# Attention tail: a second SBUF buffer for the next-to-last residual tile, with its output products moved earlier

A Trainium2 kernel in raw Bass, reviewed for correctness before it was run.

## The reference

~~~python
import numpy as np
import jax
import jax.numpy as jnp
def _softmax(x, axis=-1):
    return jax.nn.softmax(x, axis=axis)
def _gelu(x):
    return jax.nn.gelu(x, approximate=True)
def _silu(x):
    return jax.nn.silu(x)
def _sigmoid(x):
    return jax.nn.sigmoid(x)
def _layernorm(x, axis=-1, eps=1e-05):
    m = jnp.mean(x, axis=axis, keepdims=True)
    v = jnp.var(x, axis=axis, keepdims=True)
    return (x - m) / jnp.sqrt(v + eps)
def _scatter_add(tgt, idx, src, axis=0):
    return tgt.at[idx].add(src)
def _segment_sum(src, seg, n):
    return jax.ops.segment_sum(src, seg, n)
kernel_name = 'mk_macaron_d1_jaxref_r4_f77b80'
def setup_inputs(seed: int=0):
    np.random.seed(seed)
    _w = jnp.asarray
    def _L0_attn_setup():
        import jax, jax.numpy as jnp
        import numpy as np
        B, S, D = (4, 512, 256)
        KD, VD = (256, 256)
        key = jax.random.key(seed)
        ks = jax.random.split(key, 9)
        sc_in = 1.0 / np.sqrt(D)
        sc_v = 1.0 / np.sqrt(VD)
        return {'x': jax.random.normal(ks[0], (B, S, D), dtype=jnp.float32), 'Wq': jax.random.normal(ks[1], (KD, D), dtype=jnp.float32) * sc_in, 'bq': jax.random.normal(ks[2], (KD,), dtype=jnp.float32) * 0.01, 'Wk': jax.random.normal(ks[3], (KD, D), dtype=jnp.float32) * sc_in, 'bk': jax.random.normal(ks[4], (KD,), dtype=jnp.float32) * 0.01, 'Wv': jax.random.normal(ks[5], (VD, D), dtype=jnp.float32) * sc_in, 'bv': jax.random.normal(ks[6], (VD,), dtype=jnp.float32) * 0.01, 'Wo': jax.random.normal(ks[7], (D, VD), dtype=jnp.float32) * sc_v, 'bo': jax.random.normal(ks[8], (D,), dtype=jnp.float32) * 0.01}
    _L0_attn_in = _L0_attn_setup()
    def _L0_ffn_setup():
        import jax, jax.numpy as jnp
        import numpy as np
        B, S, D = (4, 512, 256)
        P = 9
        DM = D // 4
        EPS = 1e-05
        def _mix(x, mix_kernel):
            xp = jnp.pad(x, ((0, 0), (1, 1), (0, 0)))
            return mix_kernel[0] * xp[:, :-2] + mix_kernel[1] * xp[:, 1:-1] + mix_kernel[2] * xp[:, 2:]
        def _layernorm(h, gamma, beta):
            mu = jnp.mean(h, axis=-1, keepdims=True)
            var = jnp.var(h, axis=-1, keepdims=True)
            return (h - mu) * jax.lax.rsqrt(var + EPS) * gamma + beta
        key = jax.random.key(seed)
        ks = jax.random.split(key, 12)
        sc_in = 1.0 / np.sqrt(D)
        sc_mid = 1.0 / np.sqrt(DM)
        return {'x': jax.random.normal(ks[0], (B, S, D), dtype=jnp.float32), 'mix_kernel': jax.random.normal(ks[1], (3, D), dtype=jnp.float32) * 0.5, 'W1': jax.random.normal(ks[2], (P, D, DM), dtype=jnp.float32) * sc_in, 'b1': jnp.zeros((P, DM), dtype=jnp.float32), 'W2': jax.random.normal(ks[3], (P, DM, D), dtype=jnp.float32) * sc_mid, 'b2': jnp.zeros((P, D), dtype=jnp.float32), 'Wo1': jax.random.normal(ks[4], (D, DM), dtype=jnp.float32) * sc_in, 'bo1': jnp.zeros((DM,), dtype=jnp.float32), 'Wo2': jax.random.normal(ks[5], (DM, P), dtype=jnp.float32) * sc_mid, 'bo2': jnp.zeros((P,), dtype=jnp.float32), 'gamma': jnp.ones((D,), dtype=jnp.float32), 'beta': jnp.zeros((D,), dtype=jnp.float32)}
    _L0_ffn_in = _L0_ffn_setup()
    _d = {'L0_attn_x': _L0_attn_in['x'], 'L0_attn_Wq': _L0_attn_in['Wq'], 'L0_attn_bq': _L0_attn_in['bq'], 'L0_attn_Wk': _L0_attn_in['Wk'], 'L0_attn_bk': _L0_attn_in['bk'], 'L0_attn_Wv': _L0_attn_in['Wv'], 'L0_attn_bv': _L0_attn_in['bv'], 'L0_attn_Wo': _L0_attn_in['Wo'], 'L0_attn_bo': _L0_attn_in['bo'], 'L0_ffn_mix_kernel': _L0_ffn_in['mix_kernel'], 'L0_ffn_W1': _L0_ffn_in['W1'], 'L0_ffn_b1': _L0_ffn_in['b1'], 'L0_ffn_W2': _L0_ffn_in['W2'], 'L0_ffn_b2': _L0_ffn_in['b2'], 'L0_ffn_Wo1': _L0_ffn_in['Wo1'], 'L0_ffn_bo1': _L0_ffn_in['bo1'], 'L0_ffn_Wo2': _L0_ffn_in['Wo2'], 'L0_ffn_bo2': _L0_ffn_in['bo2'], 'L0_ffn_gamma': _L0_ffn_in['gamma'], 'L0_ffn_beta': _L0_ffn_in['beta']}
    _x0 = _d['L0_attn_x']
    _d['L0_attn_x'] = jax.random.normal(jax.random.fold_in(jax.random.key(seed), 1), (2, 4096, 256), dtype=_x0.dtype)
    del _x0
    return _d
def reference(L0_attn_x, L0_attn_Wq, L0_attn_bq, L0_attn_Wk, L0_attn_bk, L0_attn_Wv, L0_attn_bv, L0_attn_Wo, L0_attn_bo, L0_ffn_mix_kernel, L0_ffn_W1, L0_ffn_b1, L0_ffn_W2, L0_ffn_b2, L0_ffn_Wo1, L0_ffn_bo1, L0_ffn_Wo2, L0_ffn_bo2, L0_ffn_gamma, L0_ffn_beta):
    def _L0_attn_ref(x, Wq, bq, Wk, bk, Wv, bv, Wo, bo):
        import jax, jax.numpy as jnp
        import numpy as np
        B, S, D = (4, 512, 256)
        KD, VD = (256, 256)
        q = jnp.einsum('bsd,kd->bsk', x, Wq) + bq
        k = jnp.einsum('bsd,kd->bsk', x, Wk) + bk
        v = jnp.einsum('bsd,vd->bsv', x, Wv) + bv
        scores = jnp.einsum('bqk,bsk->bqs', q, k) / jnp.sqrt(jnp.float32(KD))
        sign_mask = jnp.sign(scores)
        sign_mask = sign_mask + (sign_mask == 0).astype(jnp.float32)
        seq = scores.shape[-1]
        causal = jnp.tril(jnp.ones((seq, seq), dtype=bool))
        masked = jnp.where(causal, scores * sign_mask, -jnp.inf)
        weights = jax.nn.softmax(masked, axis=2)
        out = jnp.einsum('bqs,bsv->bqv', weights, v)
        return jnp.einsum('bqv,dv->bqd', out, Wo) + bo
    def _L0_ffn_ref(x, mix_kernel, W1, b1, W2, b2, Wo1, bo1, Wo2, bo2, gamma, beta):
        import jax, jax.numpy as jnp
        import numpy as np
        B, S, D = (4, 512, 256)
        P = 9
        DM = D // 4
        EPS = 1e-05
        def _mix(x, mix_kernel):
            xp = jnp.pad(x, ((0, 0), (1, 1), (0, 0)))
            return mix_kernel[0] * xp[:, :-2] + mix_kernel[1] * xp[:, 1:-1] + mix_kernel[2] * xp[:, 2:]
        def _layernorm(h, gamma, beta):
            mu = jnp.mean(h, axis=-1, keepdims=True)
            var = jnp.var(h, axis=-1, keepdims=True)
            return (h - mu) * jax.lax.rsqrt(var + EPS) * gamma + beta
        x_mixed = _mix(x, mix_kernel)
        h = jnp.einsum('bsd,pdm->bspm', x_mixed, W1) + b1
        stacked_paths = jnp.einsum('bspm,pmd->bspd', h, W2) + b2
        scores = jnp.tanh(x_mixed @ Wo1 + bo1) @ Wo2 + bo2
        idx = jnp.argmax(scores, axis=-1)
        weights = jax.nn.one_hot(idx, P, dtype=stacked_paths.dtype)
        collapsed = jnp.einsum('bspd,bsp->bsd', stacked_paths, weights)
        return _layernorm(x + collapsed, gamma, beta)
    x = L0_attn_x
    x = x + 0.5 * _L0_ffn_ref(_layernorm(x, axis=-1), L0_ffn_mix_kernel, L0_ffn_W1, L0_ffn_b1, L0_ffn_W2, L0_ffn_b2, L0_ffn_Wo1, L0_ffn_bo1, L0_ffn_Wo2, L0_ffn_bo2, L0_ffn_gamma, L0_ffn_beta)
    x = x + _L0_attn_ref(_layernorm(x, axis=-1), L0_attn_Wq, L0_attn_bq, L0_attn_Wk, L0_attn_bk, L0_attn_Wv, L0_attn_bv, L0_attn_Wo, L0_attn_bo)
    x = x + 0.5 * _L0_ffn_ref(_layernorm(x, axis=-1), L0_ffn_mix_kernel, L0_ffn_W1, L0_ffn_b1, L0_ffn_W2, L0_ffn_b2, L0_ffn_Wo1, L0_ffn_bo1, L0_ffn_Wo2, L0_ffn_bo2, L0_ffn_gamma, L0_ffn_beta)
    return x
_drawn_inputs = setup_inputs
def setup_inputs(seed=0):
    import zlib
    import numpy as np
    out = dict(_drawn_inputs(seed))
    spreads = {'L0_ffn_b1': (0.0, 0.1),
     'L0_ffn_b2': (0.0, 0.1),
     'L0_ffn_bo1': (0.0, 0.1),
     'L0_ffn_bo2': (0.0, 0.1),
     'L0_ffn_gamma': (1.0, 0.2),
     'L0_ffn_beta': (0.0, 0.1)}
    factors = {'L0_attn_bq': 47.499, 'L0_attn_bk': 30.766, 'L0_attn_bv': 2.688, 'L0_attn_bo': 3.399}
    for name, (base, spread) in spreads.items():
        noise = np.random.default_rng([zlib.crc32(name.encode()), seed]).standard_normal(out[name].shape)
        drawn = base * np.exp(spread * noise) if base else spread * noise
        out[name] = jnp.asarray(drawn.astype(out[name].dtype))
    for name, factor in factors.items():
        out[name] = (out[name] * factor).astype(out[name].dtype)
    return out
~~~

## The kernel before

This version passed the check below.

Parts that the change does not touch are left out, as marked.

~~~python
import concourse.bass as bass
from concourse import mybir
from contextlib import ExitStack
F32 = mybir.dt.float32
F16 = mybir.dt.float16
ALU = mybir.AluOpType
ACT = mybir.ActivationFunctionType
AX = mybir.AxisListType
P = 128
B, S, D = 2, 4096, 256
NP, DM = 9, 64
DC = D // P
TT = 512
SUB = TT // P
NTT = B * S // TT
NT = S // TT
HC = (DM + NP * DM) // P
EPS = 1e-5
XS = 64.0
WS = 64.0
QS = 32.0
BETA = 1.0 / 16
P_LOG = 8.317766166719343
MASKED = -1e30
AHEAD = 5
SETS = 7
EARLY = 5
RING = 10
def macaron(nc, x, Wq, bq, Wk, bk, Wv, bv, Wo, bo, mix, W1, b1, W2, b2, Wo1, bo1, Wo2, bo2,
            gamma, beta, out):
    x1 = nc.dram_tensor("x1_scratch", (B, S, D), F32, kind="Internal").ap()
    x2 = nc.dram_tensor("x2_scratch", (B, S, D), F32, kind="Internal").ap()
    def tiles(a):
        return a.rearrange("b (t u p) d -> (b t) p u d", u=SUB, p=P)
    x_t, x1_t, x2_t, out_t = tiles(x), tiles(x1), tiles(x2), tiles(out)
    ctx = ExitStack()
    with ctx:
        def sb(name, shape, dt=F32):
            return ctx.enter_context(nc.sbuf_tensor(name, shape, dt))
        def sem(name):
            return ctx.enter_context(nc.semaphore(name))
# ... lines 42 to 56 left out
        NTC = S + 2
        nT = f1.take(DC * NTC)
        Ns = f1.take(SUB * D)
        N = R3[:, :]
# ... lines 61 to 71 left out
        bqkv_s = f2.take(8)
        off_s = f2.take(8)
        b1_s = f2.take(8)
        w1_s = f1.take(DC * HC * P)
        w2_s = f1.take(HC * D)
        X_AT = (RING * SUB * TT) - NT * SUB * D
        assert f1.at <= X_AT
        X = R1[:, X_AT:]
        y = f2.take(SUB * D)
        z = f2.take(SUB * D)
        xb = f2.take(SUB * D)
        a1, a2, a3 = Region(R1), Region(R2), Region(R3)
        ring = a1.take(RING * SUB * TT)
        KT_hi = a2.take(DC * S, F16)
        KT_lo = a2.take(DC * S, F16)
        KV_hi = a2.take(S // P * D, F16)
        KV_lo = a2.take(S // P * D, F16)
        q_hi = a3.take(2 * DC * TT, F16)
        q_lo = a3.take(2 * DC * TT, F16)
        pf = a3.take(2 * TT)
        p_hi = a3.take(SUB * TT, F16)
        p_lo = a3.take(SUB * TT, F16)
        U = a3.take(DC * TT)
        xr = a3.take(SUB * D)
        rows_in = [cols(X, i * SUB * D, SUB * D) for i in range(EARLY)]
        rows_in += [a3.take(SUB * D)] * (NT - EARLY)
        run_max = sb("run_max", [P, TT])
        max_row = sb("max_row", [P, TT])
        max_col = sb("max_col", [P, SUB])
        rden = sb("rden", [P, SUB])
        w1_hi = sb("w1_hi", [P, DC, HC * P], F16)
        w1_lo = sb("w1_lo", [P, DC, HC * P], F16)
        w2_hi = sb("w2_hi", [P, HC, D], F16)
        w2_lo = sb("w2_lo", [P, HC, D], F16)
        wqk_hi = sb("wqk_hi", [P, DC, D], F16)
        wqk_lo = sb("wqk_lo", [P, DC, D], F16)
        wvo = sb("wvo", [P, DC, D + 8])
        wo2 = sb("wo2", [DM + 1, NP])
        b1c = sb("b1c", [P, HC])
        bo1c = sb("bo1c", [DM, 1])
        kmix = sb("kmix", [P, DC, 3])
        gamma_b = sb("gamma_b", [P, D])
        beta_b = sb("beta_b", [P, D])
        bo_b = sb("bo_b", [P, D])
        ident = sb("ident", [P, P])
        ident16 = sb("ident16", [P, P], F16)
        tri = sb("tri", [P, P])
        expand = sb("expand", [NP, HC, P], F16)
        prio = sb("prio", [P, SUB, NP])
        half = sb("half", [P, SUB])
        th = sb("th", [DM + 1, TT])
        oh = sb("oh", [P, SUB, NP], F16)
        oh_t = sb("oh_t", [NP, TT], F16)
# ... lines 125 to 136 left out
        PS = ctx.enter_context(nc.psum_tensor("PS", [P, 8, TT], F32))
        ps_h, ps_m, ps_o, ps_n = PS[:, 0:2, :], PS[:, 2:4, :], PS[:, 4:6, :], PS[:, 6, :]
        ps_route = PS[:, 7, 0:SUB * 16].rearrange("p (u e) -> p u e", u=SUB)[:, :, 0:NP]
        ps_oh = PS[:, 7, TT // 2:].bitcast(F16)
        ps_s, ps_u, ps_x = PS[:, 0:4, :], PS[:, 4:6, :], PS[:, 6:8, :]
        waited = sem("waited")
        weights_in, w2_cleared = sem("weights_in"), sem("w2_cleared")
# ... lines 144 to 161 left out
        o_psum, y_done, xb_done, x1_done, stored = (sem("o_psum"), sem("y_done"), sem("xb_done"), sem("x1_done"),
                                                    sem("stored"))
        a_hi, a_lo, aT_psum, aT_hi, aT_lo = sem("a_hi"), sem("a_lo"), sem("aT_psum"), sem("aT_hi"), sem("aT_lo")
        q_psum, q_hi_done, spare_free = sem("q_psum"), sem("q_hi_done"), [sem("spare_free0"), sem("spare_free1")]
        s_psum, abs_done, tri_done, max_done = sem("s_psum"), sem("abs_done"), sem("tri_done"), sem("max_done")
# ... lines 167 to 173 left out
        a_rows = [sem(f"a_rows{i}") for i in range(EARLY)]
        xr_in, x2_done, x2_stored = sem("xr_in"), sem("x2_done"), sem("x2_stored")
        block = ctx.enter_context(nc.Block())
        LOADS, ATTENTION_LOADS = 15, 8
        POOL_CONSTS = NP + 9
# ... lines 179 to 185 left out
        BLOCKS = SUB * NT * (NT + 1) // 2
# ... lines 187 to 198 left out
        SPARE = 2 * NT
        def has_next(j, n):
            return not isinstance(j, int) or j + n < NT
        KEYS = 3
# ... lines 203 to 206 left out
        SPARE_BANK = 6
# ... lines 208 to 214 left out
        def is_int(j, value):
            return isinstance(j, int) and j == value
        def rows4(a):
            return a.rearrange("p (u d) -> p u d", u=SUB)
        def dram_tile(a, i):
            return a[bass.ds(i, 1)].rearrange("a p u d -> p (a u) d")
        def over_steps(eng, step):
            for j in range(3):
                step(j)
            with eng.Fori(3, NT - 3) as j:
                step(j)
            for j in range(NT - 3, NT):
                step(j)
        def over_pairs(eng, j, pair):
# ... lines 229 to 231 left out
            if not is_int(j, 2):
                with eng.Fori(1, j - 1) as m:
                    pair(m)
        def over_turns(eng, turn):
            for t in range(-AHEAD, 1):
                turn(t)
            with eng.Fori(1, NTT - AHEAD) as t:
                turn(t)
            for t in range(NTT - AHEAD, NTT + 1):
                turn(t)
        FIRST_SET = 2
# ... lines 243 to 260 left out
        FOLD_STEPS = 4 + 2 * DC
# ... lines 262 to 264 left out
        def _(sp):
            def load(dst, src, columns=False):
                sp.dma_start(dst, src, allow_slow_non_contiguous=columns).then_inc(weights_in, 16)
            def load_weights():
                w1_v = w1_s.rearrange("p (c q m) -> p c q m", c=DC, m=DM)
# ... lines 270 to 275 left out
                w2_v = w2_s.rearrange("p (c d) -> p c d", c=HC)
                sp.wait_ge(w2_cleared, 1)
                load(w2_v[0:NP, 0, :], b2)
                load(w2_v[DM:P, 0, :], w2_f[0:DM, :])
# ... lines 280 to 288 left out
            def load_attention_weights():
                def load(dst, src, columns=False):
                    sp.dma_start(dst, src, allow_slow_non_contiguous=columns).then_inc(attention_weights_in, 16)
                for i, w in enumerate((Wq, Wk, Wv)):
                    load(wqkv_s[:, i * DC * D:(i + 1) * DC * D].rearrange("p (c d) -> p c d", c=DC),
# ... lines 294 to 298 left out
            def ffn(ph, src, dst):
                g0 = ph * NTT
                def load_rows(t):
                    at = cols(X, slot(t) * SUB * D, SUB * D)
                    if isinstance(t, int) and t <= AHEAD:
                        sp.dma_start(rows4(at), dram_tile(src, t)).then_inc(x_first[t], 16)
                        return
                    n = ph * (NTT - AHEAD - 1) + t - AHEAD - 1
                    if not is_int(n, 0):
                        wait_apart(sp, x_in, 16 * n)
                    sp.dma_start(rows4(at), dram_tile(src, t)).then_inc(x_in, 16)
                def store(t):
                    wait_apart(sp, x1_done, g0 + t + 2)
                    wait_apart(sp, stored, 16 * (g0 + t + NT))
                    sp.dma_start(dram_tile(dst, t), rows4(cols(N, slot(t) * SUB * D, SUB * D))).then_inc(stored, 16)
                for t in range(NT) if ph == 0 else range(EARLY, NT):
                    load_rows(t)
                    if t == 2 and ph == 0:
                        load_weights()
                if ph == 0:
                    load_attention_weights()
                else:
                    sp.wait_ge(x2_stored, 16 * NTT + 1)
                store(0)
                load_rows(NT)
                with sp.Fori(1, NTT - NT) as t:
                    store(t)
                    load_rows(t + NT)
                if ph == 0:
                    for t in range(EARLY):
                        store(NTT - NT + t)
                        load_first(x1_t, 0, [t])
                with sp.Fori(NTT - NT + (EARLY if ph == 0 else 0), NTT) as t:
                    store(t)
            def load_first(src, i, tiles):
                for t in tiles:
                    sp.dma_start(rows4(rows_in[t]), dram_tile(src, i + t)).then_inc(f_in[t], 16)
            def attention(b):
                def load_keys(t):
                    sp.dma_start(rows4(rows_in[t]), dram_tile(x1_t, b * NT + t)).then_inc(a_in, 16)
                def load_residual(j):
                    s = b * NT + j
                    sp.wait_ge(x2_stored, 16 * s + 1)
                    sp.dma_start(rows4(xr), dram_tile(x1_t, s)).then_inc(xr_in, 16)
                def store(j):
                    s = b * NT + j
                    sp.wait_ge(x2_done, SUB * s + SUB)
                    sp.dma_start(dram_tile(x2_t, s), rows4(xr)).then_inc(x2_stored, 16)
                sp.wait_ge(stored, 16 * (NTT + NT))
                load_keys(EARLY)
                load_residual(0)
                store(0)
                load_residual(1)
                for t in range(EARLY + 1, NT):
                    sp.wait_ge(aT_lo, DC * (b * NT + t) + DC)
                    sp.wait_ge(a_lo, b * NT + t)
                    load_keys(t)
                    store(t - EARLY)
                    load_residual(t - EARLY + 1)
                with sp.Fori(NT - EARLY, NT - 2) as j:
                    store(j)
                    load_residual(j + 1)
                first = (x1_t, (b + 1) * NT) if b + 1 < B else (x2_t, 0)
                sp.wait_ge(pv_done, blocks(sp, b, NT - 1, 0) + SUB)
                load_first(*first, range(EARLY - 1))
                store(NT - 2)
                load_residual(NT - 1)
                sp.wait_ge(pv_done, blocks(sp, b, NT - 1, 1) + SUB)
                load_first(*first, range(EARLY - 1, EARLY))
                store(NT - 1)
            sp.sem_inc(x2_stored, 1)
            sp.sem_inc(stored, 16 * NT)
            ffn(0, x_t, x1_t)
            for b in range(B):
                attention(b)
            ffn(1, x2_t, out_t)
            sp.wait_ge(stored, 16 * (2 * NTT + NT))
        @block.gpsimd
        def _(pool):
            g = nc.gpsimd
            g.memset(th[DM:DM + 1, :], 1.0).then_inc(pool_const, 1)
            pool.wait_ge(pool_const, 1)
            g.memset(ident[:, :], 0.0).then_inc(pool_const, 1)
            g.memset(tri[:, :], 0.0).then_inc(pool_const, 1)
            g.memset(expand[:, :, :], 1.0).then_inc(pool_const, 1)
            g.memset(half[:, :], -0.5).then_inc(pool_const, 1)
            for e in range(NP):
                g.memset(prio[:, :, e:e + 1], float(NP - e)).then_inc(pool_const, 1)
            pool.wait_ge(pool_const, NP + 5)
            g.affine_select(out=ident[:, :], in_=ident[:, :], compare_op=ALU.not_equal, fill=1.0,
                            base=0, pattern=[[-1, P]], channel_multiplier=1).then_inc(pool_const, 1)
            g.affine_select(out=tri[:, :], in_=tri[:, :], compare_op=ALU.is_ge, fill=MASKED,
                            base=0, pattern=[[1, P]], channel_multiplier=-1).then_inc(pool_const, 1)
# ... lines 392 to 410 left out
            def ffn(ph):
                g0 = ph * NTT
                def result(t):
                    pool.wait_ge(z_done, g0 + t + 1)
                    g.tensor_tensor(rows4(z), rows4(z), gamma_b[:, :].unsqueeze(1).to_broadcast([P, SUB, D]),
                                    ALU.mult).then_inc(r_mid, 1)
                    pool.wait_ge(r_mid, g0 + t + 1)
                    pool.wait_ge(xb_done, g0 + t + 1)
                    g.tensor_tensor(cols(N, slot(t) * SUB * D, SUB * D), z, xb, ALU.add).then_inc(x1_done, 1)
                def turn(t):
# ... lines 421 to 426 left out
                    if is_tile(t):
                        pool.wait_ge(x1_done, g0 + t + 1)
                        g.tensor_tensor(rows4(xb), rows4(cols(X, slot(t) * SUB * D, SUB * D)),
                                        beta_b[:, :].unsqueeze(1).to_broadcast([P, SUB, D]), ALU.add)\
                            .then_inc(xb_done, 1)
# ... lines 432 to 444 left out
            def attention(b):
# ... lines 446 to 452 left out
                def key_low(t):
                    pool.wait_ge(a_hi, b * NT + t + 1)
                    g.tensor_tensor(cols(KV_lo, t * SUB * D, SUB * D), rows_in[t], cols(KV_hi, t * SUB * D, SUB * D),
                                    ALU.subtract).then_inc(a_lo, 1)
                pool.wait_ge(x1_done, NTT + 1)
                pool.wait_ge(pv_done, b * BLOCKS + SUB)
# ... lines 459 to 472 left out
            ffn(0)
            with pool.Fori(0, B) as b:
                attention(b)
            attention_over(pool)
            ffn(1)
        @block.vector
        def _(dve):
# ... lines 480 to 531 left out
            dve.sem_inc(hm_done, 2)
            dve.sem_inc(aT_lo, DC)
            dve.sem_inc(plo_done, 2)
            dve.sem_inc(spare_free[0], 1)
# ... lines 536 to 550 left out
            def ffn(ph):
# ... lines 552 to 636 left out
                def turn(t):
                    second, choice, mix, normal = is_tile(t), is_tile(t + 1), is_tile(t + 2), is_tile(t - 1)
                    rows = is_tile(t + AHEAD) and not (ph == 1 and early(t + AHEAD))
                    if ph == 0 and is_int(t, -2):
                        prepare_first()
# ... lines 642 to 667 left out
                    if second:
                        masked(t, 4)
                        masked_low(t, 3)
                    if rows:
                        input_sums(t + AHEAD)
                    elif first_of(ph, t):
                        first_stats(0, first_of(ph, t))
                    if second:
                        masked_low(t, 4)
                    if rows:
                        input_moments(t + AHEAD)
                    if mix:
# ... lines 680 to 692 left out
                if ph == 1:
                    dve.wait_ge(z_done, g0 + NTT)
                    dve.wait_ge(xb_done, g0 + NTT)
                    v.tensor_tensor(rows4(z), rows4(z), gamma_b[:, :].unsqueeze(1).to_broadcast([P, SUB, D]),
                                    ALU.mult).then_inc(r_mid, 1)
                    dve.wait_ge(r_mid, g0 + NTT)
                    v.tensor_tensor(cols(N, slot(NTT - 1) * SUB * D, SUB * D), z, xb, ALU.add).then_inc(x1_done, 1)
            def attention(b):
                def key_stats(t, i):
                    n = b * (NT - EARLY) + t - EARLY
                    dve.wait_ge(a_in, 16 * n + 16)
                    if not isinstance(t, int) or t > EARLY:
                        dve.wait_ge(a_shift, n)
                    row_sums(rows_in[NT - 1], 0, i, a_stat)
                    row_moments(i, a_stat, a_var, n + 1)
                def key_rows(t):
                    rows = rows_in[t]
                    dve.wait_ge(f_scaled, b * EARLY + t + 1)
                    for u in range(SUB):
                        ins = v.tensor_scalar(cols(rows, u * D, D), cols(rows, u * D, D), key_rstd[:, t, u:u + 1],
                                              key_shift[:, t, u:u + 1], ALU.mult, ALU.add)
                    ins.then_inc(a_rows[t], 1)
                def keyT_low(t, c, bank):
                    dve.wait_ge(aT_hi, DC * (b * NT + t) + c + 1)
                    v.tensor_tensor(cols(KT_lo, c * S + t * TT, TT), PS[:, bank + c, :],
                                    cols(KT_hi, c * S + t * TT, TT), ALU.subtract).then_inc(aT_lo, 1)
                def key_lows(t):
                    for c in range(DC):
                        keyT_low(t, c, key_bank(t))
                def q_low(j, c):
                    dve.wait_ge(q_hi_done, DC * (b * NT + j) + c + 1)
                    at = (j & 1) * (DC * TT) + c * TT
                    v.scalar_tensor_tensor(out=cols(q_lo, at, TT), in0=ps_x[:, c, :], scalar=QS / (XS * WS),
                                           in1=cols(q_hi, at, TT), op0=ALU.mult, op1=ALU.subtract)\
                        .then_inc(spare_free[c], 1)
                def score_max(j, m, i, diagonal, before, ring_m):
                    n = before + i
                    lo = i * P if diagonal else 0
                    at = ring_m + i * TT + lo
                    dve.wait_ge(abs_done, n + SUB + 1)
                    if diagonal:
                        v.tensor_tensor(cols(ring, at, P), cols(ring, at, P), tri[:, :], ALU.add)\
                            .then_inc(tri_done, 1)
                        dve.wait_ge(tri_done, SUB * (b * NT + j) + i + 1)
                    if isinstance(m, int) and m == 0 and i == 0:
                        v.tensor_copy(run_max[:, :], cols(ring, at, TT)).then_inc(max_done, 1)
                    else:
                        dve.wait_ge(max_done, n)
                        v.tensor_tensor(run_max[:, lo:], run_max[:, lo:], cols(ring, at, TT - lo), ALU.max)\
                            .then_inc(max_done, 1)
                def shifted(i, diagonal, ring_n):
                    lo = i * P if diagonal else 0
                    at = ring_n + i * TT + lo
                    v.tensor_tensor(cols(ring, at, TT - lo), cols(ring, at, TT - lo), max_row[:, lo:], ALU.subtract)\
                        .then_inc(sub_done, 1)
                def p_low(i, diagonal, before):
                    lo = i * P if diagonal else 0
                    dve.wait_ge(phi_done, before + i + 1)
                    v.tensor_tensor(p_lo[:, i * TT + lo:(i + 1) * TT], pf[:, (i % 2) * TT + lo:(i % 2 + 1) * TT],
                                    p_hi[:, i * TT + lo:(i + 1) * TT], ALU.subtract).then_inc(plo_done, 1)
                def output(s, u):
                    if u == 0:
                        dve.wait_ge(xr_in, 16 * s + 16)
                    dve.wait_ge(out_psum, SUB * s + u + 1)
                    v.reciprocal(rden[:, u:u + 1], ps_x[:, u % 2, D:D + 1]).then_inc(rden_done, 1)
                    dve.wait_ge(rden_done, SUB * s + u + 1)
                    v.scalar_tensor_tensor(out=cols(xr, u * D, D), in0=ps_x[:, u % 2, 0:D],
                                           scalar=rden[:, u:u + 1], in1=cols(xr, u * D, D),
                                           op0=ALU.mult, op1=ALU.add).then_inc(x2_done, 1)
                def superblock(j, m, diagonal):
                    before, ring_m = blocks(dve, b, j, m), ring_at(dve, j, m)
                    return [(j, m, i, diagonal, before, ring_m) for i in range(SUB)]
                def one_by_one(j, m, diagonal):
                    return [[x] for x in superblock(j, m, diagonal)]
                def group(maxima, value, beside):
                    if value:
                        v_before, v_ring = blocks(dve, b, *value[:2]), ring_at(dve, *value[:2])
                    for i in range(SUB):
                        if value:
                            if i == 0 and is_int(value[1], 0):
                                dve.wait_ge(spare_free[1], b * SPARE + spare(value[0]) + 2)
                            shifted(i, value[2], v_ring)
                            if i >= 1:
                                p_low(i - 1, value[2], v_before)
                            elif not is_int(value[1], 0):
                                p_low(SUB - 1, False, v_before - SUB)
                        for maximum in maxima[i] if maxima else []:
                            score_max(*maximum)
                        beside(i)
                    if value and value[2]:
                        p_low(SUB - 1, True, v_before)
                    beside(SUB)
                def step(j):
                    s = b * NT + j
                    late = not isinstance(j, int) or j >= 2
                    if has_keys(j):
                        key_stats(j + KEYS, FIRST_SET)
                    dve.wait_ge(maxT_psum, s + 1)
                    v.tensor_reduce(max_col[:, :], rows4(ps_x[:, 0, :]), AX.X, ALU.max).then_inc(spare_free[0], 1)
                    def first(i):
                        if is_int(j, 0) and i == SUB:
                            for c in range(DC):
                                q_low(j + 2, c)
                    def last_pair(i):
                        if has_next(j, 2):
                            if is_int(j, 1) and i in (2, 3):
                                q_low(j + 2, i - 2)
                            if not is_int(j, 1) and i < DC:
                                q_low(j + 2, i)
                        if has_keys(j) and i == 3:
                            keyT_low(j + KEYS, 0, SPARE_BANK)
                    def diagonal(i):
                        if has_keys(j) and i == 0:
                            keyT_low(j + KEYS, 1, SPARE_BANK)
                        if has_o(j) and not is_int(j, NT - 1) and i >= 1:
                            output(s - 1, i - 1)
                    def first_pair(i):
                        if is_int(j, NT - 1):
                            for u in ((), (), (0, 1), (2,), (3,))[i]:
                                output(s - 1, u)
                    more, nxt = has_next(j, 1), j + 1
                    def pair(m):
                        if not more:
                            maxima = []
                        elif is_int(m, 0):
                            x = superblock(nxt, 1, False)
                            maxima = [begun[2:3], [begun[3], x[0]], x[1:3], x[3:]]
                        else:
                            maxima = one_by_one(nxt, m + 1, False)
                        group(maxima, (j, m, False), first_pair if is_int(m, 0) else lambda i: None)
                    if more:
                        begun = superblock(nxt, 0, False)
                        group([[x] for x in begun[:2]] + [[], []] if late else [[x] for x in begun], None, first)
                    over_pairs(dve, j, pair)
                    if has_o(j):
                        group(one_by_one(nxt, j, False) if more else [], (j, j - 1, False), last_pair)
                    group(one_by_one(nxt, nxt, True) if more else [], (j, j, True), diagonal)
                for t in range(EARLY - 1):
                    key_lows(t)
                    if t in (1, 2):
                        for c in range(DC):
                            q_low(t - 1, c)
                    if t < 2:
                        key_rows(EARLY - 2 + t)
                group(one_by_one(0, 0, True), None, lambda i: None)
                key_lows(EARLY - 1)
                over_steps(dve, step)
                first_stats(b + 1, range(1))
                for u in range(SUB):
                    output(b * NT + NT - 1, u)
                first_stats(b + 1, range(1, EARLY))
            ffn(0)
            with dve.Fori(0, B) as b:
                attention(b)
            ffn(1)
        @block.scalar
        def _(act):
# ... lines 850 to 854 left out
            def ffn(ph):
# ... lines 856 to 873 left out
                def keep(t):
                    if ph == 1 and is_int(t, AHEAD - 1):
                        act.wait_ge(x2_stored, 16 * NTT + 1)
                    if early(t):
                        if beside(ph, t):
# ... lines 879 to 898 left out
                def hidden(t, c):
# ... lines 900 to 904 left out
                    if not is_int(t, 0):
                        act.wait_ge(hm_done, k - HC + 3)
                    rows = slice(DM if c == 0 else 0, P)
                    a.activation(hb[rows, c * TT:(c + 1) * TT], ps_h[rows, c % 2, :], ACT.Identity,
                                 bias=b1c[rows, c:c + 1], scale=1.0 / WS).then_inc(hb_done, 1)
                def one_hot(t):
                    act.wait_ge(ohT_psum, g0 + t + 1)
# ... lines 912 to 962 left out
            def attention(b):
                def key_rows(t):
                    rows = rows_in[t if isinstance(t, int) else NT - 1]
                    first = isinstance(t, int) and t < EARLY
                    if first:
# ... lines 968 to 972 left out
                    for u in range(SUB):
                        ins = a.activation(cols(rows, u * D, D), cols(rows, u * D, D), ACT.Identity,
                                           bias=shifts[:, u:u + 1], scale=scales[:, u:u + 1])
                    ins.then_inc(done, 1)
                def key_high(t):
                    rows_wait(act, b, t)
                    a.activation(cols(KV_hi, t * SUB * D, SUB * D), rows_in[t if isinstance(t, int) else NT - 1],
                                 ACT.Copy).then_inc(a_hi, 1)
                def keyT_high(t, c, bank):
# ... lines 982 to 987 left out
                def q_high(j, c):
                    act.wait_ge(q_psum, DC * (b * NT + j) + c + 1)
                    a.activation(cols(q_hi, (j & 1) * (DC * TT) + c * TT, TT), ps_x[:, c, :], ACT.Copy,
                                 scale=QS / (XS * WS)).then_inc(q_hi_done, 1)
                def absolute(i, diagonal, before, ring_m):
# ... lines 993 to 1028 left out
                def step(j):
                    more, more2 = has_next(j, 1), has_next(j, 2)
                    def maxima():
                        act.wait_ge(maxrow_psum, b * NT + j + 1)
                        a.activation(max_row[:, :], ps_x[:, 1, :], ACT.Copy, bias=-P_LOG).then_inc(spare_free[1], 1)
                    def first(i):
                        if i == 1:
# ... lines 1036 to 1085 left out
            ffn(0)
            with act.Fori(0, B) as b:
                attention(b)
            attention_over(act)
            ffn(1)
        @block.tensor
        def _(pe):
            t_ = nc.tensor
            def split_product(dst, pairs, start, stop, skip=False):
# ... lines 1095 to 1101 left out
                return ins
            def transpose_rows(dst, rows, c):
                for u in range(SUB):
                    ins = t_.transpose(dst[:, u * P:(u + 1) * P], cols(rows, u * D + c * P, P), ident[:, :])
                return ins
            def fold():
# ... lines 1108 to 1217 left out
            def attention(b):
                def keys(t, c, bank):
                    rows_wait(pe, b, t)
                    transpose_rows(PS[:, bank + c, :], rows_in[t if isinstance(t, int) else NT - 1], c)\
                        .then_inc(aT_psum, 1)
                def keys_wait(t):
                    pe.wait_ge(aT_lo, DC * (b * NT + t) + 2 * DC)
                def query(j, k, c):
                    pe.wait_ge(spare_free[c], k + 1)
                    split_product(ps_x[:, c, :],
                                  [((wqk_hi[:, d, c * P:(c + 1) * P], wqk_lo[:, d, c * P:(c + 1) * P]),
                                    (cols(KT_hi, d * S + j * TT, TT), cols(KT_lo, d * S + j * TT, TT)))
# ... lines 1230 to 1238 left out
                def values(before, m, i, diagonal):
# ... lines 1240 to 1247 left out
                    ins.then_inc(pv_done, 1)
                def output(s, k, u):
                    if u == 0:
                        pe.wait_ge(u_done, s + 2)
# ... lines 1252 to 1255 left out
                    for c in range(DC):
                        ins = t_.matmul(ps_x[:, u % 2, 0:D + 1], U[:, c * TT + u * P:c * TT + (u + 1) * P],
                                        wvo[:, c, 0:D + 1], start=c == 0, stop=c == DC - 1)
                    ins.then_inc(out_psum, 1)
# ... lines 1260 to 1274 left out
                def step(j):
                    s = b * NT + j
                    k = b * SPARE + spare(j)
                    if has_o(j) and not is_int(j, 1):
                        pe.wait_ge(x2_done, SUB * s - SUB - 1)
                    pe.wait_ge(spare_free[0], k + 1)
                    pe.wait_ge(max_done, blocks(pe, b, j + 1, 0))
                    for u in range(SUB):
                        ins = t_.transpose(ps_x[:, 0, u * P:(u + 1) * P], run_max[:, u * P:(u + 1) * P], ident[:, :])
                    ins.then_inc(maxT_psum, 1)
                    def max_row_back():
                        if has_o(j) and not is_int(j, 1):
                            pe.wait_ge(x2_done, SUB * s - SUB)
                        pe.wait_ge(spare_free[0], k + 2)
                        pe.wait_ge(spare_free[1], k + 1)
                        for u in range(SUB):
                            ins = t_.transpose(ps_x[:, 1, u * P:(u + 1) * P], max_col[:, u:u + 1].to_broadcast([P, P]),
                                               ident[:, :])
                        ins.then_inc(maxrow_psum, 1)
                    def first(i):
                        if i == 0:
                            max_row_back()
                        if is_int(j, 0) and i >= 2:
                            query(j + 2, k + 1, i - 2)
                    def first_pair(i):
                        if has_next(j, 2) and i < DC:
                            if i == 0:
                                keys_wait(j + 2)
                            query(j + 2, k + 1, i)
                        if is_int(j, NT - 1):
                            for u in ((0, 1), (2,), (3,), ())[i]:
                                output(s - 1, k + 1, u)
                    def last_pair(i):
                        if is_int(j, 1):
                            first_pair(i)
                        if has_keys(j) and i < DC:
                            pe.wait_ge(spare_free[i], k + 2 + int(has_next(j, 2)))
                            keys(j + KEYS, i, SPARE_BANK)
                        if i == SUB - 1 and not is_int(j, NT - 1):
                            if has_keys(j):
                                pe.wait_ge(aT_lo, DC * (b * NT + j + KEYS) + DC + 1)
                            output(s - 1, k + 1 + int(has_next(j, 2)), 0)
                    def diagonal(i):
                        if has_o(j) and i < SUB - 1 and not is_int(j, NT - 1):
                            if has_keys(j) and i == 0:
                                keys_wait(j + KEYS)
                            output(s - 1, k + 1 + int(has_next(j, 2)), i + 1)
                    if has_next(j, 1):
                        group((j + 1, 1, is_int(j, 0)), None, first)
                    else:
                        max_row_back()
                    if is_int(j, 0):
                        keys_wait(EARLY - 1)
                        pe.wait_ge(a_lo, b * NT + EARLY)
                    elif isinstance(j, int) and j >= EARLY:
                        pe.wait_ge(a_lo, b * NT + j + 1)
                    wait_apart(pe, u_done, s + 1)
                    over_pairs(pe, j, lambda m: group((j + 1, m + 2, False) if has_next(j, 1) else None, (j, m, False),
                                                      first_pair if is_int(m, 0) else lambda i: None))
                    if has_o(j):
                        group((j + 1, j + 1, True) if has_next(j, 1) else None, (j, j - 1, False), last_pair)
                    group((j + 2, 0, False) if has_next(j, 2) else None, (j, j, True), diagonal)
                pe.wait_ge(y_done, 2 * NTT + 2)
                pe.wait_ge(u_done, b * NT + 1)
                for t in range(EARLY - 1):
                    if t == 1:
                        pe.wait_ge(fold_step, FOLD_STEPS)
                        pe.wait_ge(abs_done, b * BLOCKS + SUB)
                        pe.wait_ge(x2_stored, 16 * (b * NT) + 1)
                    if t >= 2:
                        keys_wait(t - 2)
                    for c in range(DC):
                        keys(t, c, key_bank(t))
                    if t in (1, 2):
                        keys_wait(t - 1)
                        for c in range(DC):
                            query(t - 1, b * SPARE + t - 1, c)
                keys_wait(EARLY - 2)
                group((0, 0, True), None, lambda i: None)
                for c in range(DC):
                    keys(EARLY - 1, c, key_bank(EARLY - 1))
                group((1, 0, False), None, lambda i: None)
                over_steps(pe, step)
                pe.wait_ge(x2_done, SUB * (b * NT + NT - 1))
                for u in range(SUB):
                    output(b * NT + NT - 1, b * SPARE + SPARE, u)
            ffn(0)
            with pe.Fori(0, B) as b:
                attention(b)
            attention_over(pe)
            ffn(1)
_INS = ["L0_attn_x", "L0_attn_Wq", "L0_attn_bq", "L0_attn_Wk", "L0_attn_bk", "L0_attn_Wv", "L0_attn_bv", "L0_attn_Wo",
        "L0_attn_bo", "L0_ffn_mix_kernel", "L0_ffn_W1", "L0_ffn_b1", "L0_ffn_W2", "L0_ffn_b2", "L0_ffn_Wo1",
        "L0_ffn_bo1", "L0_ffn_Wo2", "L0_ffn_bo2", "L0_ffn_gamma", "L0_ffn_beta"]
def kernel(**inputs):
    import numpy as _np
    import concourse.bacc as _bacc
    from concourse.bass_utils import run_bass_kernel_spmd as _run
    nc = _bacc.Bacc("TRN2", target_bir_lowering=False, num_devices=1)
    arrays, args = {}, []
    for name in _INS:
        a = _np.ascontiguousarray(inputs[name])
        arrays[f"in_{name}"] = a
        args.append(nc.dram_tensor(f"in_{name}", a.shape, mybir.dt.from_np(a.dtype), kind="ExternalInput").ap())
    out = nc.dram_tensor("out_0", (B, S, D), F32, kind="ExternalOutput").ap()
# ... lines 1380 to 1383 left out
~~~

## The change

Once the last key tile has been consumed, its row buffer `rows_in[NT - 1]` stands idle for the rest of a batch. The change lends it, as `xr_beside`, to the residual of query tile `NT - 2`, so that the residual of tile `NT - 1` can go into `xr` without waiting for tile `NT - 2` to be stored. With both residuals loaded ahead, TensorE issues the first two output products of tile `NT - 2` before the first pair of the last step. VectorE finishes those outputs two blocks earlier. Added waits protect the borrowed buffer at both ends.

~~~diff
--- before.py
+++ after.py
@@ -94,8 +94,9 @@
         U = a3.take(DC * TT)
         xr = a3.take(SUB * D)
         rows_in = [cols(X, i * SUB * D, SUB * D) for i in range(EARLY)]
         rows_in += [a3.take(SUB * D)] * (NT - EARLY)
+        xr_beside = rows_in[NT - 1]
         run_max = sb("run_max", [P, TT])
         max_row = sb("max_row", [P, TT])
         max_col = sb("max_col", [P, SUB])
         rden = sb("rden", [P, SUB])
@@ -335,17 +336,19 @@
                     sp.dma_start(rows4(rows_in[t]), dram_tile(src, i + t)).then_inc(f_in[t], 16)
             def attention(b):
                 def load_keys(t):
                     sp.dma_start(rows4(rows_in[t]), dram_tile(x1_t, b * NT + t)).then_inc(a_in, 16)
-                def load_residual(j):
+                def load_residual(j, rows=xr):
                     s = b * NT + j
-                    sp.wait_ge(x2_stored, 16 * s + 1)
-                    sp.dma_start(rows4(xr), dram_tile(x1_t, s)).then_inc(xr_in, 16)
-                def store(j):
+                    if rows is xr:
+                        sp.wait_ge(x2_stored, 16 * (s - 1 if is_int(j, NT - 1) else s) + 1)
+                    sp.dma_start(rows4(rows), dram_tile(x1_t, s)).then_inc(xr_in, 16)
+                def store(j, rows=xr):
                     s = b * NT + j
                     sp.wait_ge(x2_done, SUB * s + SUB)
-                    sp.dma_start(dram_tile(x2_t, s), rows4(xr)).then_inc(x2_stored, 16)
+                    sp.dma_start(dram_tile(x2_t, s), rows4(rows)).then_inc(x2_stored, 16)
                 sp.wait_ge(stored, 16 * (NTT + NT))
+                sp.wait_ge(x2_stored, 16 * (b * NT) + 1)
                 load_keys(EARLY)
                 load_residual(0)
                 store(0)
                 load_residual(1)
@@ -354,16 +357,21 @@
                     sp.wait_ge(a_lo, b * NT + t)
                     load_keys(t)
                     store(t - EARLY)
                     load_residual(t - EARLY + 1)
-                with sp.Fori(NT - EARLY, NT - 2) as j:
+                with sp.Fori(NT - EARLY, NT - 3) as j:
                     store(j)
                     load_residual(j + 1)
+                sp.wait_ge(aT_lo, DC * (b * NT + NT) + DC)
+                sp.wait_ge(a_lo, b * NT + NT)
+                load_residual(NT - 2, xr_beside)
+                store(NT - 3)
+                sp.wait_ge(xr_in, 16 * (b * NT + NT - 1))
+                load_residual(NT - 1)
                 first = (x1_t, (b + 1) * NT) if b + 1 < B else (x2_t, 0)
                 sp.wait_ge(pv_done, blocks(sp, b, NT - 1, 0) + SUB)
                 load_first(*first, range(EARLY - 1))
-                store(NT - 2)
-                load_residual(NT - 1)
+                store(NT - 2, xr_beside)
                 sp.wait_ge(pv_done, blocks(sp, b, NT - 1, 1) + SUB)
                 load_first(*first, range(EARLY - 1, EARLY))
                 store(NT - 1)
             sp.sem_inc(x2_stored, 1)
@@ -749,16 +757,16 @@
                     lo = i * P if diagonal else 0
                     dve.wait_ge(phi_done, before + i + 1)
                     v.tensor_tensor(p_lo[:, i * TT + lo:(i + 1) * TT], pf[:, (i % 2) * TT + lo:(i % 2 + 1) * TT],
                                     p_hi[:, i * TT + lo:(i + 1) * TT], ALU.subtract).then_inc(plo_done, 1)
-                def output(s, u):
+                def output(s, u, rows=xr):
                     if u == 0:
                         dve.wait_ge(xr_in, 16 * s + 16)
                     dve.wait_ge(out_psum, SUB * s + u + 1)
                     v.reciprocal(rden[:, u:u + 1], ps_x[:, u % 2, D:D + 1]).then_inc(rden_done, 1)
                     dve.wait_ge(rden_done, SUB * s + u + 1)
-                    v.scalar_tensor_tensor(out=cols(xr, u * D, D), in0=ps_x[:, u % 2, 0:D],
-                                           scalar=rden[:, u:u + 1], in1=cols(xr, u * D, D),
+                    v.scalar_tensor_tensor(out=cols(rows, u * D, D), in0=ps_x[:, u % 2, 0:D],
+                                           scalar=rden[:, u:u + 1], in1=cols(rows, u * D, D),
                                            op0=ALU.mult, op1=ALU.add).then_inc(x2_done, 1)
                 def superblock(j, m, diagonal):
                     before, ring_m = blocks(dve, b, j, m), ring_at(dve, j, m)
                     return [(j, m, i, diagonal, before, ring_m) for i in range(SUB)]
@@ -807,10 +815,10 @@
                         if has_o(j) and not is_int(j, NT - 1) and i >= 1:
                             output(s - 1, i - 1)
                     def first_pair(i):
                         if is_int(j, NT - 1):
-                            for u in ((), (), (0, 1), (2,), (3,))[i]:
-                                output(s - 1, u)
+                            for u in ((0, 1), (2,), (3,), (), ())[i]:
+                                output(s - 1, u, xr_beside)
                     more, nxt = has_next(j, 1), j + 1
                     def pair(m):
                         if not more:
                             maxima = []
@@ -1300,11 +1308,10 @@
                         if has_next(j, 2) and i < DC:
                             if i == 0:
                                 keys_wait(j + 2)
                             query(j + 2, k + 1, i)
-                        if is_int(j, NT - 1):
-                            for u in ((0, 1), (2,), (3,), ())[i]:
-                                output(s - 1, k + 1, u)
+                        if is_int(j, NT - 1) and i < 2:
+                            output(s - 1, k + 1, 2 + i)
                     def last_pair(i):
                         if is_int(j, 1):
                             first_pair(i)
                         if has_keys(j) and i < DC:
@@ -1328,8 +1335,11 @@
                         pe.wait_ge(a_lo, b * NT + EARLY)
                     elif isinstance(j, int) and j >= EARLY:
                         pe.wait_ge(a_lo, b * NT + j + 1)
                     wait_apart(pe, u_done, s + 1)
+                    if is_int(j, NT - 1):
+                        for u in range(2):
+                            output(s - 1, k + 1, u)
                     over_pairs(pe, j, lambda m: group((j + 1, m + 2, False) if has_next(j, 1) else None, (j, m, False),
                                                       first_pair if is_int(m, 0) else lambda i: None))
                     if has_o(j):
                         group((j + 1, j + 1, True) if has_next(j, 1) else None, (j, j - 1, False), last_pair)
~~~

## The check

The check is the build for the chip, then a run in the instruction-level simulator with its race detector on. The run must end, and the outputs must be finite and agree with the reference within bounds. The ways it can end:

A. it passes
B. a data race: two accesses to the same memory (SBUF, PSUM or DRAM) that nothing orders, a PSUM bank conflict among them
C. a semaphore race: a wait that different increments can meet, or an increment or clear that is not ordered with a wait and can change what the wait sees
D. deadlock or hang: instructions wait on each other for ever, whether the build finds the cycle, the simulator stops, or the run times out
E. NaN or inf turns up in an output or on the way
F. wrong values: finite, but they differ from the reference by more than the check allows
G. a read of memory that was never written or still holds another tile's data, or an access out of bounds
H. the build refuses the kernel: no space, an operand or instruction that the hardware rules do not allow, or a check of the builder such as low-precision accumulation
I. the chip stops the program with an error

## The review, before the run

Numbers used: NT=8, SUB=4, DC=2, EARLY=5, and s = 8b+j.

**Taking over `rows_in[7]`.** The last readers of key tile 7 are the TensorE transposes, ScalarE `key_high` and Pool `key_low`. The new `sp.wait_ge(aT_lo, DC * (b * NT + NT) + DC)` equals the seed 2 plus two per tile through tile 7. The `a_lo` wait of 8b+8 is the eighth `key_low`, which itself waits for `a_hi`. Safe.

**Giving it back.** `store(6, xr_beside)` reads it. The next batch's `load_keys(5)` now follows `x2_stored >= 16*8b+1`, the total of all earlier stores. In the second FFN the buffer lies under the last slot of N. The visible ScalarE wait for `16 * NTT + 1` at `AHEAD - 1` should cover that slot. Safe as far as the shown lines go.

**`xr` for tile 7.** `load_residual(7)` waits for 16*(8b+6)+1, which is stores 0 to 5 of this batch. Store 5 is the last earlier reader of `xr`. Safe.

**`x2_stored`.** Stores 6 and 7 can now be in flight together. No visible wait asks for the value between them, only for the total 16*(8b+8)+1. Safe.

**PSUM and liveness in step 7.** The early `output(s - 1, k + 1, u)` keeps the same `k + 1`. `max_row_back()` precedes it, and `wait_apart(pe, u_done, s + 1)` already demands U of tile 6. Outputs 0 and 1 use banks 6 and 7; outputs 2 and 3 reuse them after VectorE.

VectorE now trails TensorE by one block instead of two. If TensorE does `values(0)` before its `beside(0)`, it needs `p_low(0)`. VectorE issues that at i=1, before its own `output(6,2)`. The same holds for i=2 and output 3, so no cycle appears.

**`xr_in`, the place that deserves the least trust.** Before the change each residual load was issued only after `x2_stored` showed the preceding store. That store needed `x2_done`, and VectorE had already waited for the preceding load. Only one increment of `xr_in` could therefore be outstanding.

Now `load_residual(6, xr_beside)` skips that wait because of `if rows is xr:`. The SP order is:
- `load_residual(5)` from the last trip of `Fori(NT - EARLY, NT - 3)`
- the `aT_lo` and `a_lo` waits
- `load_residual(6, xr_beside)`
- `store(5)`

Neither wait orders load 6 behind the completion of load 5. `aT_lo` for key tile 7 is reached in VectorE's step 4, at i=0 of the diagonal group. Load 5 is issued only after store 4, whose outputs run in step 5. `a_lo` for tile 7 comes from Pool after `key_high(7)` and has no link to load 5 either. Both DMAs can be in flight, each adding 16 to `xr_in`.

For b=0, `xr_in` is 80 when both are issued. VectorE's `output(5, 0)` waits for `16 * s + 16` = 96. Sixteen increments from load 6, or a mixture from both loads, can meet that wait while `xr` is still being filled. Being issued on one queue does not help: the Trainium skill's DMA page says completion is not FIFO per issuing engine, and that two DMAs in flight sharing a semaphore can satisfy a wait early.

The new `sp.wait_ge(xr_in, 16 * (b * NT + NT - 1))` separates load 7 from load 6 only. A matching wait for 16*(8b+6) before load 6, or a separate semaphore, is absent. The rest of the kernel guards this case: `x_in` and `stored` are serialised explicitly, and `f_in` and `x_first` have one semaphore per tile.

In simulated time both loads probably land long before the read in step 6, so the values would be right. The complaint would be about the ambiguous wait. A data-race report on `xr` is the other form it could take.

**Shapes and numerics.** Both buffers are SUB*D fp32 columns and the arithmetic is unchanged.

Chances: A 14%, B 10%, C 67%, D 4%, E 1%, F 2%, G 1%, H 1%, I 0%.
Forecast: C.

## The result

The version failed with a semaphore race.

~~~text
SemaphoreRace: DVE (I-13445) waits for semaphore $211 xr_in >= 96, which can be met by SP (I-260) (incremented it to 96) and also by SP (I-265) (incremented it to 112): on hardware the wait may pass after either.
~~~

## The repair

A later version passed the same check. Against the failing version:

~~~diff
--- before.py
+++ after.py
@@ -357,18 +357,19 @@
                     sp.wait_ge(a_lo, b * NT + t)
                     load_keys(t)
                     store(t - EARLY)
                     load_residual(t - EARLY + 1)
                 with sp.Fori(NT - EARLY, NT - 3) as j:
                     store(j)
                     load_residual(j + 1)
                 sp.wait_ge(aT_lo, DC * (b * NT + NT) + DC)
                 sp.wait_ge(a_lo, b * NT + NT)
+                sp.wait_ge(xr_in, 16 * (b * NT + NT - 2))
                 load_residual(NT - 2, xr_beside)
                 store(NT - 3)
                 sp.wait_ge(xr_in, 16 * (b * NT + NT - 1))
                 load_residual(NT - 1)
                 first = (x1_t, (b + 1) * NT) if b + 1 < B else (x2_t, 0)
                 sp.wait_ge(pv_done, blocks(sp, b, NT - 1, 0) + SUB)
                 load_first(*first, range(EARLY - 1))
                 store(NT - 2, xr_beside)
                 sp.wait_ge(pv_done, blocks(sp, b, NT - 1, 1) + SUB)
~~~

## Why

**The wait in the message.** The only VectorE wait on `xr_in` in the printed code is in `output`: `dve.wait_ge(xr_in, 16 * s + 16)`. The value 96 gives s = 5, so it is the output of query tile 5 in batch 0. In batch 1 the same tile would wait for 16*13+16 = 224.

**The two increments.** Every residual load adds 16 to `xr_in`. In batch 0, SP issues them in this order, up to tile 6:
- `load_residual(0)` and `load_residual(1)`, reaching 16 and 32
- tiles 2 and 3 in the loop over t = 6 and 7, reaching 48 and 64
- tiles 4 and 5 in `Fori(NT - EARLY, NT - 3)`, whose trips are j = 3 and 4, reaching 80 and 96
- `load_residual(NT - 2, xr_beside)`, tile 6, reaching 112

By these values I-260 is the load of tile 5 and I-265 is the load of tile 6.

**Why nothing ordered them.** Before the change, each residual load waited in `load_residual` for the preceding store. That store needed `x2_done`, and VectorE reaches `x2_done` only after its own wait on the preceding load. The semaphore was therefore serialised as a side effect of there being one buffer.

The change puts that wait under `if rows is xr:`. For `xr_beside` it is skipped, which is correct for the buffer, because tile 6 no longer overwrites `xr`. The same wait had also kept the `xr_in` increments apart, and that use was lost.

The waits left in front of load 6 are on `aT_lo` and `a_lo`. They show that key tile 7 has been consumed, and they say nothing of load 5. Both loads can be in flight, so the increment to 96 and the increment to 112 have no order against VectorE's wait for 96.

**The repair.** It is one line, `sp.wait_ge(xr_in, 16 * (b * NT + NT - 2))`, before `load_residual(NT - 2, xr_beside)`. For batch 0 it waits for 96 and for batch 1 for 224, the totals through tile 5 of each batch. Load 6 is now issued only after load 5 has landed, so no increment of load 6 can count towards the wait for 96.

This cures the fault: it creates the missing order and does not hide the wait from the checker. It cannot block for ever, since load 5 was issued earlier in the same SP stream and waits on nothing after it. The other lines of the hunk are context.

The failing version already held the matching line one load later, `sp.wait_ge(xr_in, 16 * (b * NT + NT - 1))`. It keeps load 7 behind load 6 and does nothing between loads 5 and 6.

**Lines that the repair leaves as they are.** The new `x2_stored` wait at the head of `attention`, the `x2_stored` arithmetic for the last tile, the borrowed buffer and the moved outputs on TensorE and VectorE all stay in the version that passed.

**Not settled.** The message names instructions and not source lines; the mapping comes from the counted values. Whether the wait would ever have passed early, or any output value changed, is not shown. A separate semaphore for the borrowed buffer would be another way out, not run.

## On a chip

It could do harm on a chip: the Trainium skill's page "DMA: Bandwidth & Descriptors" says that two DMAs in flight on one semaphore can fill a wait's count before the first has fully landed, and gives stale partitions seen on trn2. Here VectorE would then read, and write back in place, rows of `xr` that load 5 has not yet delivered. No hardware run is shown, and in the code most of a step's VectorE work lies between the last output of tile 4, which load 5 waits on by way of store 4, and this wait, so it may seldom or never strike.

## The review in hindsight

The review forecast C and named the wait, the two loads and the missing line. The deciding step was asking what the skipped wait had protected besides the buffer: "Only one increment of `xr_in` could therefore be outstanding." It then checked that "Neither wait orders load 6 behind the completion of load 5", and the wait it found absent, 16*(8b+6), is the one the repair adds.

One step is too broad: "Sixteen increments from load 6, or a mixture from both loads, can meet that wait while `xr` is still being filled." The DMA page says an engine's increment lands only after every earlier write from that engine. Both sides of these loads have 128 partitions outermost, which puts each load on all 16 engines. All sixteen increments of load 6 would then imply that load 5's data had landed. The mixture, some engines counted twice and others not at all, is the real danger.

"For b=0, `xr_in` is 80 when both are issued" is likewise the least value; load 5 may already have landed by then. Neither point changes the verdict.

## What to carry to other kernels

When a second buffer lets a load skip a wait, list everything that wait ordered, the load's own completion semaphore included. For each semaphore that DMAs increment, check that no later DMA on it can be issued before the earlier one has landed whenever some wait asks for the value between them. If a buffer wait no longer gives that order, wait for the running total before issuing the next DMA, or give each buffer in flight its own semaphore.
